# A change to a kernel

A Trainium2 kernel in raw Bass. Each change is traced through the code before it is run; then its result is given, and at the end why.

## The inputs

The reference program's inputs, by name, type and shape:

~~~text
x: float32 [4, 1024, 256]
ctx_1024: float32 [4, 77, 256]
L0_ffn_gate_w: float32 [16, 256]
L0_ffn_gate_b: float32 [16]
L0_ffn_We1: float32 [16, 256, 128]
L0_ffn_be1: float32 [16, 128]
L0_ffn_We2: float32 [16, 128, 256]
L0_ffn_be2: float32 [16, 256]
L0_ffn_We3: float32 [16, 256, 128]
L0_ffn_be3: float32 [16, 128]
L0_ffn_ws1: float32 [256, 256]
L0_ffn_bs1: float32 [256]
L0_ffn_ws2: float32 [256, 256]
L0_ffn_bs2: float32 [256]
L0_ffn_ws3: float32 [256, 256]
L0_ffn_bs3: float32 [256]
~~~

## The kernel

This version passes the check below. Parts that the changes do not touch are left out, as marked.

~~~python
import concourse.bass as bass
from concourse import mybir
ALU = mybir.AluOpType
ACT = mybir.ActivationFunctionType
AX = mybir.AxisListType
F32 = mybir.dt.float32
BF16 = mybir.dt.bfloat16
I32 = mybir.dt.int32
P = 128
QUAD = 32
B, S, D = 4, 1024, 256
CTX = 77
KC = D // P
CH = S // QUAD
W = CH + 1
CUT = 16
PARTS = ((0, CUT), (CUT, 40), (40, CTX))
NT = CTX + QUAD - 1
MASK_CUTS = (72, 36, 12, 0)
MASK_HALF = 36
TILES = B * S // P
TOK = B * S
E = 16
G = 4
I = 128
MS = 2
SLOT_TILES = (2 * TOK + E * (P - 1)) // P
SPARE_TILES = 16
RG = TOK + P
ROW = D + 2
WD = D + 2
XW = D + E + 1
XM = D + E
DUMP = 2 * TOK
BIG = 1e30
TINY = 1.2e-38
EPS = 1e-5
ROUND = 1.5 * 2.0 ** 23
GT = 8
LAG = 2
EARLY = 5
CONSTS = 10
def build(nc, x, ctx, gate_w, gate_b, we1, be1, we2, be2, we3, be3, ws1, bs1, ws2, bs2, ws3, bs3, out):
    def sb(name, shape, dt=F32):
        return nc.alloc_sbuf_tensor(name, shape, dt)
    def ps(name, shape, dt=F32):
        return nc.alloc_psum_tensor(name, shape, dt)
    def sem(name):
        return nc.alloc_semaphore(name)
    cost_skew = nc.dram_tensor("cost_skew", (P, NT * W), F32, kind="Internal").ap()
    mask_skew = nc.dram_tensor("mask_skew", (P, NT * CH), BF16, kind="Internal").ap()
    slot_rows = nc.dram_tensor("slot_rows", (E * RG + SPARE_TILES * P, ROW), F32, kind="Internal").ap()
    results = nc.dram_tensor("results", (DUMP, D), F32, kind="Internal").ap()
    top = [(nc.sbuf_base + 63) // 64 * 64]
    def size(shape, dt):
        n = 2 if dt is BF16 else 4
        for k in shape[1:]:
            n *= k
        return (n + 31) // 32 * 32
    def place(name, shape, dt=F32, at=None):
        cursor = top if at is None else at
        off = cursor[0]
        cursor[0] = off + size(shape, dt)
        assert cursor[0] <= nc.sbuf_usable_end, (name, cursor[0])
        return nc.alloc_sbuf_tensor_at(name, shape, dt, offset=off)
# ... lines 66 to 75 left out
    xk = place("xk", [P, TILES, XW])
# ... lines 77 to 88 left out
    before = place("before", [P, P], BF16)
    onesb = place("onesb", [P, P], BF16)
# ... lines 91 to 108 left out
    R = place("R", [P, NT + 1, W])
    m_at = top[0]
    M = place("M", [P, NT, W])
# ... lines 112 to 114 left out
    F = place("F", [P, NT, W])
    v_at = top[0]
    V = place("V", [P, NT + 1, W], BF16)
# ... lines 118 to 120 left out
    A = place("A", [P, NT + 1, W], BF16)
# ... lines 122 to 127 left out
    ctx_parts = place("ctx_parts", [CTX, 3, B, XW], BF16)
# ... lines 129 to 188 left out
    back += [place(f"back{g}", [P, 4, 2, D], at=cursor) for g in range(4, 8)]
    psT = [[ps(f"psT{h}{c}", [P, 4, P]) for c in range(KC)] for h in range(2)]
    psD = [ps(f"psD{h}", [P, 4, P]) for h in range(2)]
    psC = [ps(f"psC{i}", [P, 512]) for i in range(2)]
    psA = [psC[c][:, 0:B * CTX] for c in range(KC)]
    psM = psD[1][:, :, :].rearrange("p a b -> p (a b)")[:, 0:B * CTX]
    psS = psC[0][:, 384:384 + CTX]
    psG = psC[0][:, 464:464 + E]
    psW = psD[0][:, 0, 0:KC * E].rearrange("p (c e) -> p c e", c=KC)
    psQ = psC[1][0:CTX, 0:B * E].rearrange("i (b e) -> i b e", b=B)
    psL = psD[0][:, :, :].rearrange("p a b -> p (a b)").rearrange("p (t e) -> p t e", e=E)
    psR = psD[1][:, :, :].rearrange("p a b -> p (a b)").rearrange("p (t e) -> p t e", e=E)
    psN = psC[0][:, 0:E]
    psB = psC[1][:, 0:D]
    psX = [psD[h][:, 0:2, :].rearrange("p a b -> p (a b)") for h in range(2)]
    psH = [psT[0][h][:, 0:2, :].rearrange("p a b -> p (a b)") for h in range(2)]
    psY = [psT[1][h][:, 0:2, :].rearrange("p a b -> p (a b)") for h in range(2)]
    psZ = [[psT[1][j][:, :, :].rearrange("p a b -> p (a b)") for j in range(2)], [psC[j][:, :] for j in range(2)]]
    def z_bank(g, j):
        return psZ[0 if g < 2 else 1][j]
    w13f = w13[:, :, :, :].rearrange("p c e i -> p (c e i)")
    w2f = w2[:, :, :].rearrange("p e d -> p (e d)")
    b2f = b2[:, :, :].rearrange("p e d -> p (e d)")
    def live(i, c):
        return not isinstance(i, int) or 0 <= 8 * i + c < SLOT_TILES
    def head(i, c):
        return isinstance(i, int) and 8 * i + c < 0
    def load_expert(eng, regs, i, c):
        eng.reg_load(regs[c % 4], etab[0:1, bass.ds(8 * i + c, 1)])
    def expert(eng, regs, c):
        return eng.snap(regs[c % 4], min_val=0, max_val=(E - 1) * WD)
    LOOPS = (SLOT_TILES - 16) // 8
    def pipeline(eng, step):
        for c in range(-1, 15):
            step(0, c)
        with eng.Fori(1, LOOPS + 1) as i:
            for c in range(7, 15):
                step(i, c)
        for c in range(8 * LOOPS + 15, SLOT_TILES + 3):
            step(0, c)
# ... lines 229 to 261 left out
    mask_turned = sem("mask_turned")
    maskT_ready = sem("maskT_ready")
    maskT_act = sem("maskT_act")
    parts_ready = sem("parts_ready")
    x_nat = sem("x_nat")
    gathered = sem("gathered")
    x2_ready = sem("x2_ready")
# ... lines 269 to 280 left out
    x2T_ready = sem("x2T_ready")
# ... lines 282 to 308 left out
    x_gate_ready = sem("x_gate_ready")
# ... lines 310 to 341 left out
    with nc.Block() as block:
        @block.sync
        def _(sp):
# ... lines 345 to 387 left out
            for g in range(4):
                sp.dma_start(xk[:, 8 * g:8 * g + 8, 0:D], xn_dram[:, 8 * g:8 * g + 8, :]).then_inc(x_nat, 16)
            def read_rows(lo, hi):
                for b in range(B):
                    src = bass.AP(tensor=mask_skew.tensor, offset=(b * QUAD * NT + lo) * CH,
                                  ap=[[(NT + 1) * CH, QUAD], [1, (hi - lo) * CH]])
                    sp.dma_start(maskU[QUAD * b:QUAD * b + QUAD, lo:hi, :].rearrange("p i w -> p (i w)"),
                                 src).then_inc(mask_in, 16)
# ... lines 396 to 411 left out
            def load_slots(i, u):
                sp.reg_load(sp_row[u % 4], rowtab[0:1, bass.ds(8 * i + u, 1)])
                at = sp.snap(sp_row[u % 4], min_val=0, max_val=E * RG + (SPARE_TILES - 1) * P)
                sp.dma_start(xs[:, u, :], slot_rows[bass.ds(at, P), :]).then_inc(xs_loaded[u], 16)
            def load_later(i, u):
                sp.wait_ge(x_turned, 8 * i + u - 7)
                sp.wait_ge(id_copied, 8 * i + u - 7)
                load_slots(i, u)
# ... lines 420 to 436 left out
            def load_results(g):
                sp.dma_start(back[g][:, :, :, :], results_in[:, 4 * g:4 * g + 4, :, :]).then_inc(tail_in[g], 16)
# ... lines 439 to 444 left out
            for g in range(8):
                sp.wait_ge(combined, g + 1)
                sp.dma_start(out_nat[:, 4 * g:4 * g + 4, :], xk[:, 4 * g:4 * g + 4, 0:D]).then_inc(out_done, 16)
            for u in range(8):
                sp.wait_ge(res_out[u], 16 * len(range(u, SLOT_TILES, 8)))
            sp.wait_ge(out_done, 16 * 8)
        @block.gpsimd
        def _(pool):
# ... lines 453 to 461 left out
            pool.memset(bs2_rows[:, :], 0.0).then_inc(bs2_zeroed, 1)
            pool.memset(onesb[:, :], 1.0).then_inc(pool_step, 1)
            pool.memset(before[:, :], 1.0).then_inc(pool_step, 1)
            pool.memset(low_e[:, :, :], TINY).then_inc(pool_step, 1)
# ... lines 466 to 470 left out
            pool.iota(rev_e[:, :], [[-1, E]], base=E, channel_multiplier=0,
                      allow_small_or_imprecise_dtypes=True).then_inc(const_ready, 1)
            pool.iota(lanes[:, :], [[-1, 8]], base=7, channel_multiplier=0,
                      allow_small_or_imprecise_dtypes=True).then_inc(const_ready, 1)
            pool.iota(first_row[:, :], [[RG, E]], base=0, channel_multiplier=0,
                      allow_small_or_imprecise_dtypes=True).then_inc(const_ready, 1)
            for n, (lo, each) in enumerate(((0, TOK // (P // 2)), (P // 2, P // (P // 2)))):
                pool.wait_ge(const_ready, 7 + n)
                pool.iota(base_e[lo:lo + P // 2, :], [[each, E]], base=0, channel_multiplier=0,
                          allow_small_or_imprecise_dtypes=True).then_inc(const_ready, 1)
            pool.wait_ge(const_ready, 9)
            pool.iota(ids[:, :], [[2, TILES]], base=0, channel_multiplier=2 * TILES,
                      allow_small_or_imprecise_dtypes=True).then_inc(const_ready, 1)
            pool.memset(fill[:, 0:D], 0.0).then_inc(fill_ready, 1)
            pool.iota(fill[:, D:ROW], [[1, 2]], base=DUMP, channel_multiplier=1,
                      allow_small_or_imprecise_dtypes=True).then_inc(fill_ready, 1)
            pool.wait_ge(ctx_loaded, 16)
            pool.tensor_copy(ctx_rest[:, :, :], ctx_sb[:, :, :])
            pool.tensor_copy(ctx_parts[:, 0, :, 0:D], ctx_sb[:, :, :]).then_inc(split_step, 1)
            pool.wait_ge(split_step, 1)
            pool.tensor_tensor(ctx_rest[:, :, :], ctx_rest[:, :, :], ctx_parts[:, 0, :, 0:D],
                               ALU.subtract).then_inc(split_step, 1)
            pool.wait_ge(split_step, 2)
            pool.tensor_copy(ctx_parts[:, 1, :, 0:D], ctx_rest[:, :, :]).then_inc(split_step, 1)
            pool.wait_ge(split_step, 3)
            pool.tensor_tensor(ctx_rest[:, :, :], ctx_rest[:, :, :], ctx_parts[:, 1, :, 0:D],
                               ALU.subtract).then_inc(split_step, 1)
            pool.wait_ge(split_step, 4)
            pool.tensor_copy(ctx_parts[:, 2, :, 0:D], ctx_rest[:, :, :]).then_inc(split_step, 1)
            pool.wait_ge(split_step, 5)
            pool.wait_ge(ctx_gate_read, 1)
            left, whole = ctx_rest[:, :, 0:E + 1], ctx_sb[:, :, 0:E + 1]
            pool.tensor_copy(left, whole)
            pool.tensor_copy(ctx_parts[:, 0, :, D:XW], whole).then_inc(split_step, 1)
            for part in range(2):
                pool.wait_ge(split_step, 6 + 2 * part)
                pool.tensor_tensor(left, left, ctx_parts[:, part, :, D:XW], ALU.subtract).then_inc(split_step, 1)
                pool.wait_ge(split_step, 7 + 2 * part)
                ins = pool.tensor_copy(ctx_parts[:, part + 1, :, D:XW], left)
                if part == 0:
                    ins.then_inc(split_step, 1)
            ins.then_inc(parts_ready, 2)
            pool.wait_ge(mask_turned, 4)
            pool.iota(tile_no[:, :], [[1, SLOT_TILES]], base=0, channel_multiplier=0,
                      allow_small_or_imprecise_dtypes=True).then_inc(tables_ready, 1)
            pool.wait_ge(tables_ready, 1)
            pool.iota(tile_row[:, :], [[P, SLOT_TILES]], base=0, channel_multiplier=1,
                      allow_small_or_imprecise_dtypes=True).then_inc(tables_ready, 1)
            for T in range(TILES):
                pool.wait_ge(routed, T // GT + 1)
# ... lines 521 to 525 left out
            def send(i, u):
                pool.wait_ge(y_read, 8 * i + u + 1)
                pool.sem_inc(passed, 1)
                pool.indirect_dma_start(
                    out=results, out_offset=bass.IndirectOffsetOnAxis(ap=idx[:, u:u + 1], axis=0),
                    in_=ys[:, u % 4, :], in_offset=None, bounds_check=DUMP - 1,
                    oob_is_err=False).then_inc(res_out[u], 16)
# ... lines 533 to 538 left out
        def _(act):
# ... lines 540 to 548 left out
            def copy_turned(n):
                act.wait_ge(turned, n + 1)
                if n >= 2:
                    act.wait_ge(dist_ready, n - 1)
                for c in range(KC):
                    ins = act.activation(xT[:, n % 2, c, :, :], psT[n % 2][c][:, :, :], ACT.Copy)
                ins.then_inc(xT_act, 1)
            def inverse_std(h):
                s = slice(CH // 2 * h, CH // 2 * (h + 1))
                act.wait_ge(var_ready, h + 1)
                act.activation(sm[:, 3, s], sm[:, 2, s], ACT.Ln).then_inc(log_ready, 1)
                act.wait_ge(log_ready, h + 1)
                act.activation(sm[:, 1, s], sm[:, 3, s], ACT.Exp, scale=-0.5).then_inc(std_ready, 1)
            def scaled(n):
                act.wait_ge(dist_ready, n + 1)
                act.wait_ge(norm_ready, n // 4 + 1)
                for k in range(4 * n, 4 * n + 4):
                    ins = act.activation(cost[:, :, 1 + k], psD[n % 2][:, k % 4, 0:CTX], ACT.Identity,
                                         scale=sm[:, 1, k:k + 1], bias=sm[:, 9, k:k + 1])
                ins.then_inc(dist_act, 1)
# ... lines 569 to 605 left out
            act.wait_ge(x_gated, 8)
            act.activation(xk[:, :, D:XM], psL, ACT.Copy).then_inc(x_gate_ready, 1)
            for T in range(TILES):
                if T >= 2:
                    act.wait_ge(x_mean_step, T - 1)
                act.activation(psC[0][:, T % 2 * D:T % 2 * D + D], xk[:, T, 0:D], ACT.Copy, scale=-1.0 / D,
                               accum_out=xk[:, T, XM:XW]).then_inc(x_mean_step, 1)
            act.wait_ge(bs2_loaded, 16)
            act.wait_ge(bs2_zeroed, 1)
# ... lines 615 to 621 left out
            act.activation(bs2_rows[2 * QUAD:2 * QUAD + 1, :], psB[2 * QUAD:2 * QUAD + 1, :],
                           ACT.Copy).then_inc(bs2_split, 1)
            act.wait_ge(mask_turned, 4)
            for b in range(B):
                for q in (1, 3):
                    src = psT[q // 2][q % 2][0:CTX, :, :].rearrange("p a b -> p (a b)").bitcast(BF16)
                    src = src.rearrange("i (k p) -> i p k", k=8)
                    ins = act.activation(maskT[:, QUAD * b:QUAD * b + QUAD, 8 * q:8 * q + 8],
                                         src[:, QUAD * b:QUAD * b + QUAD, :], ACT.Copy)
                ins.then_inc(maskT_act, 1)
            act.wait_ge(const_ready, CONSTS)
            act.activation(stage[:, :, D:D + 1], ids[:, :].unsqueeze(2), ACT.Copy).then_inc(ids_staged, 1)
            def turned2(n):
                act.wait_ge(x2_turned, n + 1)
                lo = n % 2 * 2 * P
                act.activation(x2T[:, n // 2, :, lo:lo + 2 * P],
                               psD[0][:, :, :].rearrange("p (c u) t -> p c (u t)", c=KC),
                               ACT.Copy).then_inc(x2T_ready, 1)
            def stage_tile(T):
                act.activation(stage[:, T, 0:D], xk[:, T, 0:D], ACT.Identity, scale=sm[:, 1, T:T + 1],
                               bias=sm[:, 4, T:T + 1]).then_inc(staged, 1)
            def exponentials(g):
                act.wait_ge(shifted, g + 1)
                act.activation(orig[:, GT * g:GT * g + GT, :], t1[:, :, :], ACT.Exp).then_inc(expd, 1)
            def shared_silu_half(g, m):
                act.wait_ge(h_ready, 2 * g + m + 1)
                if g >= 2:
                    act.wait_ge(z_ready, 2 * (g - 1))
                act.activation(silu[:, g % 2, m, :], psT[m][0][:, :, :].rearrange("p a b -> p (a b)"), ACT.Silu,
                               bias=sb1[:, m:m + 1]).then_inc(silu_ready, 1)
            def squares(*Ts):
                for T in Ts:
                    if T >= TILES:
                        continue
                    act.wait_ge(x2_ready, T + 1)
                    if T >= 2:
                        act.wait_ge(squared2, T - 1)
                    act.activation(square[:, T % 2, :], xk[:, T, 0:D], ACT.Square, bias=xk[:, T, XM:XW],
                                   accum_out=sm[:, 2, T:T + 1]).then_inc(squared2, 1)
# ... lines 661 to 715 left out
        def _(pe):
# ... lines 717 to 727 left out
            def centre():
                pe.wait_ge(ctxT_ready, KC)
                for c in range(KC):
                    mm = pe.matmul(psM, mean_w[:, :], ctxT[:, c, :, :].rearrange("p b i -> p (b i)"),
                                   start=(c == 0), stop=(c == KC - 1))
                mm.then_inc(mean_spread, 1)
                pe.wait_ge(squares_ready, KC)
                for b in range(B):
                    for c in range(KC):
                        mm = pe.matmul(psS[QUAD * b:QUAD * b + QUAD, :], ones[:, :], ctx_sq[:, c, b, :],
                                       start=(c == 0), stop=(c == KC - 1))
                mm.then_inc(aa_spread, 1)
            def warm_up(n):
                for _ in range(n):
                    pe.matmul(psT[1][1][:, :, :].rearrange("p a b -> p (a b)"), onesb[:, :],
                              onesb[:, :].unsqueeze(1).to_broadcast([P, 4, P]), start=True, stop=True)
            def turn(n):
                h = n % 2
                pe.wait_ge(x_loaded[n // 2], 16)
                if n >= 2:
                    pe.wait_ge(xT_act, n - 1)
                for c in range(KC):
                    for k in range(4):
                        mm = pe.transpose(psT[h][c][:, k, :], xc[:, 4 * n + k, c * P:(c + 1) * P], ident[:, :])
                mm.then_inc(turned, 1)
            def distances(n):
# ... lines 754 to 783 left out
            def turn_nat(n):
                if n >= 2:
                    pe.wait_ge(nat_copied, n - 1)
                for c in range(KC):
                    for k in range(4):
                        mm = pe.transpose(psT[n % 2][c][:, k, :], xk[:, 4 * n + k, c * P:(c + 1) * P], ident[:, :])
                mm.then_inc(nat_turned, 1)
            def gate(n):
                pe.wait_ge(nat_copied, n + 1)
                for k in range(4):
                    for c in range(KC):
                        mm = pe.matmul(psL[:, 4 * n + k, :], xT[:, n % 2, c, k, :], gwT[:, c, :],
                                       start=(c == 0), stop=(c == KC - 1))
                mm.then_inc(x_gated, 1)
# ... lines 798 to 809 left out
            pe.wait_ge(bs2_step, 1)
            pe.matmul(psB, ident[:, :], bs2b[:, :], start=True, stop=False)
            pe.matmul(psB, minus[:, :], bs2_part[:, 0, :], start=False, stop=True).then_inc(bs2_left, 1)
            pe.wait_ge(bs2_step, 2)
            pe.matmul(psB, ident[:, :], bs2b[:, :], start=True, stop=False)
            pe.matmul(psB, minus[:, :], bs2_part[:, 0, :], start=False, stop=False)
            pe.matmul(psB, minus[:, :], bs2_part[:, 1, :], start=False, stop=True).then_inc(bs2_left, 1)
            pe.wait_ge(const_ready, CONSTS)
            pe.wait_ge(nat_copied, 8)
            pe.wait_ge(mask_ready, len(MASK_CUTS))
            warm_up(16)
            pe.wait_ge(mask_in, 2 * 16 * B)
            for q in range(4):
                dst = psT[q // 2][q % 2][0:CTX, :, :].rearrange("p a b -> p (a b)").bitcast(BF16)
                for k in range(8):
                    mm = pe.transpose(dst[:, k * P:(k + 1) * P], maskU[:, :, 8 * q + k], identb[:, :])
                mm.then_inc(mask_turned, 1)
            def gather(T):
                if T % GT == 0:
                    pe.wait_ge(maskT_ready, T // GT + 1)
                    pe.wait_ge(maskT_act, T // GT + 1)
                if T >= 2:
                    pe.wait_ge(x2_ready, T - 1)
                b, j = T // 8, T % 8
                lhs = maskT[:, 32 * b + 4 * j:32 * b + 4 * j + 4, :].rearrange("i p k -> i (p k)")
                for part in range(3):
                    mm = pe.matmul(psC[T % 2][:, 0:XW], lhs, ctx_parts[:, part, b, :], start=(part == 0), stop=(part == 2))
                mm.then_inc(gathered, 1)
            def turn2(n):
                pe.wait_ge(staged, 2 * n + 2)
                if n:
                    pe.wait_ge(x2T_ready, n)
                else:
                    pe.wait_ge(x_gate_ready, 1)
                for u in range(2):
                    for c in range(KC):
                        mm = pe.transpose(psD[0][:, 2 * c + u, :], stage[:, 2 * n + u, c * P:(c + 1) * P], ident[:, :])
                mm.then_inc(x2_turned, 1)
            def ranks(g):
                pe.wait_ge(oh_ready, g + 1)
                out_ = psR[:, GT * g:GT * g + GT, :]
                pe.matmul(out_, before[:, :], ohb[:, GT * g:GT * g + GT, :], start=True, stop=False)
                pe.matmul(out_, onesb[:, :], base_e[:, :].unsqueeze(1).to_broadcast([P, GT, E]), start=False, stop=False)
                if g:
                    pe.matmul(out_, onesb[:, :], prevb[:, g, :].unsqueeze(1).to_broadcast([P, GT, E]),
                              start=False, stop=False)
                for t in range(GT - 1):
                    later = GT - 1 - t
                    mm = pe.matmul(psR[:, GT * g + t + 1:GT * g + GT, :], onesb[:, :],
                                   ohb[:, GT * g + t, :].unsqueeze(1).to_broadcast([P, later, E]),
                                   start=False, stop=(t == GT - 2))
                mm.then_inc(ranked, 1)
            def shared_h_part(g, m, w):
                if w == 0:
                    if g == 0:
                        pe.wait_ge(maskT_ready, B)
                        pe.wait_ge(maskT_act, B)
                    elif m == 0 or g > 2:
                        pe.wait_ge(act_ready, 2 * g - 1 + m)
                    else:
                        pe.wait_ge(z_used, 2 * g)
                    pe.wait_ge(x2T_ready, 2 * g + 2)
                for c in range(KC):
                    mm = pe.matmul(psT[m][w][:, :, :].rearrange("p a b -> p (a b)"),
# ... lines 874 to 877 left out
            def shared_h(g, m):
                for w in range(2):
                    shared_h_part(g, m, w)
            def shared_z_tile(g, j, u):
                if j == u == 0:
                    pe.wait_ge(act_ready, 2 * g + 2)
                if u == 0:
                    if g == 2:
                        pe.wait_ge(x2_ready, TILES)
                        pe.wait_ge(fill_rows_ready, 2)
                    elif g > 2:
                        pe.wait_ge(z_used, 2 * (g - 1) + j + 1)
                z = z_bank(g, j)[:, u * D:(u + 1) * D]
                pe.matmul(z, onesb[0:3 * QUAD, :], bs2_rows[0:3 * QUAD, :], start=True, stop=False)
                for m in range(MS):
                    mm = pe.matmul(z, silu[:, g % 2, m, (2 * j + u) * P:(2 * j + u + 1) * P], sw2[:, m, :],
# ... lines 894 to 896 left out
            def shared_z(g):
                for j in range(2):
                    for u in range(2):
                        shared_z_tile(g, j, u)
            pe.wait_ge(parts_ready, 3)
            pe.wait_ge(shared_small, 96)
            pe.wait_ge(bs2_split, 1)
            pe.wait_ge(x_mean_step, TILES)
            for T in range(GT + 5):
                gather(T)
            warm_up(6)
            for n in range(3):
                turn2(n)
                warm_up((4, 4, 0)[n])
            ranks(0)
            turn2(3)
            for T in range(GT + 5, 2 * GT + 2):
                gather(T)
            warm_up(8)
            for g in range(1, TILES // GT):
                n = GT * (g + 1)
                more = n < TILES
                if g >= 2:
                    shared_z(g - 2)
                if more:
                    gather(n + 2)
                    gather(n + 3)
                if g == 1:
                    warm_up(4)
                for pair in range(GT // 2):
                    turn2(GT // 2 * g + pair)
                    shared_h_part(g - 1, pair // 2, pair % 2)
                    if pair == 1 and more:
                        gather(n + 4)
                ranks(g)
                for T in range(n + 5, min(n + GT + 2, TILES)):
                    gather(T)
            pe.wait_ge(totals_ready, 1)
            pe.wait_ge(x2_ready, TILES)
            pe.matmul(psN, onesb[:, :], prevb[:, TILES // GT, :], start=True, stop=True).then_inc(counted, 1)
            pe.wait_ge(x2T_ready, TILES // 2)
            for g in range(TILES // GT - 1, EARLY):
                shared_h(g, 0)
                shared_z(g - 1)
                shared_h(g, 1)
            shared_z(EARLY - 1)
            pe_expert = [pe.alloc_register(f"pe_expert{u}") for u in range(4)]
            def pe_step_of(i, c):
                q = 8 * i + c
                if live(i, c + 1):
                    r = c + 1
# ... lines 948 to 966 left out
                if live(i, c - 2):
# ... lines 968 to 971 left out
                    pe.matmul(psY[c % 2], hgT[:, (c - 2) % 4, :], w2f[:, bass.ds(e, D)],
                              start=True, stop=True).then_inc(y_done, 1)
            pe.wait_ge(etab_ready, 1)
            pe.wait_ge(expert_weights_loaded, 112)
# ... lines 976 to 985 left out
        def _(dve):
            done = [0]
            def link(ins):
                done[0] += 1
                ins.then_inc(dve_step, 1)
                dve.wait_ge(dve_step, done[0])
            def start(ins):
                done[0] += 1
                ins.then_inc(dve_step, 1)
            def settle():
                dve.wait_ge(dve_step, done[0])
            def variance(s, ready):
                me, m2e, mo, m2o = (stats[:, s, i] for i in (1, 2, 4, 5))
                dve.tensor_tensor(sm[:, 6, s], m2e, m2o, ALU.add)
                link(dve.tensor_tensor(sm[:, 5, s], me, mo, ALU.subtract))
                link(dve.tensor_tensor(sm[:, 5, s], sm[:, 5, s], sm[:, 5, s], ALU.mult))
                link(dve.scalar_tensor_tensor(out=sm[:, 6, s], in0=sm[:, 5, s], scalar=D / 4.0, in1=sm[:, 6, s],
                                              op0=ALU.mult, op1=ALU.add))
                dve.tensor_scalar(sm[:, 2, s], sm[:, 6, s], 1.0 / D, EPS, ALU.mult, ALU.add).then_inc(ready, 1)
            def half(h):
                return slice(CH // 2 * h, CH // 2 * (h + 1))
            def statistics(g):
                dve.wait_ge(x_loaded[g], 16)
                for k in range(8 * g, 8 * g + 8):
                    ins = dve.bn_stats(stats[:, k, :], xc[:, k, :])
                start(ins)
            def inverse_root(s, row=2):
                v, r, t = sm[:, row, s], sm[:, 1, s], sm[:, 8, s]
                link(dve.tensor_tensor(t, r, r, ALU.mult))
                link(dve.tensor_tensor(t, t, v, ALU.mult))
                link(dve.tensor_scalar(t, t, -0.5, 1.5, ALU.mult, ALU.add))
                link(dve.tensor_tensor(r, r, t, ALU.mult))
            def norms(h):
                s = half(h)
                r, t = sm[:, 1, s], sm[:, 8, s]
                dve.wait_ge(std_ready, h + 1)
                inverse_root(s)
                link(dve.tensor_tensor(t, r, r, ALU.mult))
                dve.tensor_tensor(sm[:, 9, s], sm[:, 6, s], t, ALU.mult).then_inc(norm_ready, 1)
            def squared(n):
                dve.wait_ge(dist_ready, n + 1)
                dve.wait_ge(norm_ready, n // 4 + 1)
                for k in range(4 * n, 4 * n + 4):
                    ins = dve.tensor_scalar(cost[:, :, 1 + k], psD[n % 2][:, k % 4, 0:CTX], sm[:, 1, k:k + 1],
                                            sm[:, 9, k:k + 1], ALU.mult, ALU.add)
                ins.then_inc(dist_dve, 1)
# ... lines 1032 to 1061 left out
            def clip(part):
                lo, hi = PARTS[part]
                c = cost[:, lo:hi, 1:W]
                ins = dve.tensor_tensor(c, c, aa_row[:, lo:hi].unsqueeze(2).to_broadcast([P, hi - lo, CH]), ALU.add)
                if part == 0:
                    link(ins)
                    ins = dve.tensor_scalar(c, c, 0.0, None, ALU.max)
                ins.then_inc(clipped, 1)
            def refine(part):
                lo, hi = PARTS[part]
                c, r, d, i = (m[:, lo:hi, 1:W] for m in (cost, root, rest, inv))
                if part == 0:
                    dve.wait_ge(clipped, 1)
                dve.wait_ge(inverted, part + 1)
                link(dve.tensor_tensor(r, c, i, ALU.mult))
                link(dve.scalar_tensor_tensor(out=d, in0=r, scalar=-0.5, in1=i, op0=ALU.mult, op1=ALU.mult))
                dve.scalar_tensor_tensor(out=c, in0=d, scalar=1.5, in1=r, op0=ALU.add,
                                         op1=ALU.mult).then_inc(cost_ready[part], 1)
# ... lines 1080 to 1092 left out
            def left_wins(t):
                dve.tensor_tensor(M[:, t, 1:W], R[:, t + 1, 0:CH], M[:, t, 1:W], ALU.is_lt)
# ... lines 1095 to 1114 left out
            def flags(t):
                return dve.scalar_tensor_tensor(out=cst[:, t, 0:CH], in0=F[:, t, 1:W], scalar=0.5, in1=M[:, t, 1:W],
                                                op0=ALU.mult, op1=ALU.max)
            left = list(range(1, QUAD)) + [0]
            link(flags(NT - 1))
            def rev(tns, t):
                return bass.AP(tensor=tns, offset=t * W + CH, ap=[[tns.shape[1] * W, P], [-1, W]])
            def path(t):
                return dve.scalar_tensor_tensor(out=mask[:, t, :], in0=V[:, t, 1:W], scalar=1.0,
                                                in1=A[:, t + 1, 0:CH], op0=ALU.is_ge, op1=ALU.subtract)
# ... lines 1125 to 1130 left out
                if t:
                    dve.stream_shuffle(A[:, t, CH:W], V[:, t, 0:1], left)
                    start(dve.scalar_tensor_tensor(out=A[:, t, 0:CH], in0=cst[:, t, 0:CH], scalar=0.5,
                                                   in1=V[:, t, 0:CH], op0=ALU.mult, op1=ALU.is_lt))
                ins = path(t)
                if t:
                    settle()
                if t in MASK_CUTS:
                    ins.then_inc(mask_ready, 1)
            dve.wait_ge(mask_turned, 4)
            for b in range(B):
                for q in (0, 2):
                    src = psT[q // 2][q % 2][0:CTX, :, :].rearrange("p a b -> p (a b)").bitcast(BF16)
                    src = src.rearrange("i (k p) -> i p k", k=8)
                    ins = dve.tensor_copy(maskT[:, QUAD * b:QUAD * b + QUAD, 8 * q:8 * q + 8],
                                          src[:, QUAD * b:QUAD * b + QUAD, :])
                ins.then_inc(maskT_ready, 1)
            def take(*Ts):
                for T in Ts:
                    if T >= TILES:
                        continue
                    dve.wait_ge(gathered, T + 1)
                    dve.tensor_tensor(xk[:, T, :], psC[T % 2][:, 0:XW], xk[:, T, :], ALU.add).then_inc(x2_ready, 1)
            def shared_act_half(g, m):
                dve.wait_ge(silu_ready, 2 * g + m + 1)
                dve.scalar_tensor_tensor(out=silu[:, g % 2, m, :],
                                         in0=psT[m][1][:, :, :].rearrange("p a b -> p (a b)"),
                                         scalar=sb3[:, m:m + 1], in1=silu[:, g % 2, m, :],
                                         op0=ALU.add, op1=ALU.mult).then_inc(act_ready, 1)
            def shared_act(g):
                for m in range(MS):
                    shared_act_half(g, m)
            def shared_add(g):
                for j in range(2):
                    n = 2 * g + j
                    dve.wait_ge(z_ready, n + 1)
                    pair = xk[:, 2 * n:2 * n + 2, 0:D]
                    dve.tensor_tensor(pair, z_bank(g, j).rearrange("p (t d) -> p t d", t=2), pair,
                                      ALU.add).then_inc(z_used, 1)
            def over_e(ap):
                return ap.unsqueeze(2).to_broadcast([P, GT, E])
            def line(a):
                return a[:, :, :].rearrange("p t e -> p (t e)")
            def select(g):
                s = slice(GT * g, GT * g + GT)
                po = orig[:, s, :]
                HE = GT * E
                dve.wait_ge(expd, g + 1)
                link(dve.tensor_reduce(r2[:, :], po, AX.X, ALU.add))
                link(dve.reciprocal(r2[:, :], r2[:, :]))
                link(dve.tensor_tensor(po, po, over_e(r2[:, :]), ALU.mult))
                link(dve.tensor_tensor(score[:, :, :], po, gb[:, :].unsqueeze(1).to_broadcast([P, GT, E]), ALU.add))
                pr = score[:, :, :].rearrange("p t (h two) -> p (t h) two", two=2)
                hi, lo = (line(a)[:, 0:HE // 2] for a in (t1, t2))
                dve.tensor_tensor(hi, pr[:, :, 0], pr[:, :, 1], ALU.max)
                link(dve.tensor_tensor(lo, pr[:, :, 0], pr[:, :, 1], ALU.min))
                hi2, lo2 = (a.rearrange("p (g two) -> p g two", two=2) for a in (hi, lo))
                gsf, gkf, gpf = (line(a) for a in (gs, gk, gp))
                dve.tensor_tensor(gsf, hi2[:, :, 0], hi2[:, :, 1], ALU.max)
                dve.tensor_tensor(gkf, hi2[:, :, 0], hi2[:, :, 1], ALU.min)
                link(dve.tensor_tensor(gpf, lo2[:, :, 0], lo2[:, :, 1], ALU.max))
                link(dve.tensor_tensor(gkf, gkf, gpf, ALU.max))
                link(dve.tensor_tensor(gsf, gsf, gkf, ALU.add))
                sq = [P, GT, G, G]
                other = gs[:, :, :].unsqueeze(2).to_broadcast(sq)
                own = gs[:, :, :].unsqueeze(3).to_broadcast(sq)
                v4 = t1[:, :, :].rearrange("p t (g h) -> p t g h", g=G)
                low4 = low_e[:, :, :].unsqueeze(1).to_broadcast(sq)
                link(dve.tensor_tensor(v4, own, other, ALU.subtract))
                link(dve.tensor_tensor(v4, v4, low4, ALU.is_lt))
                link(dve.tensor_reduce(gk[:, :, :], v4, AX.X, ALU.add))
                link(dve.tensor_scalar(gpf, gkf, 1.5, -BIG, ALU.is_ge, ALU.mult))
                sc4, t34 = (a[:, :, :].rearrange("p t (g h) -> p (t g) h", g=G) for a in (score, t3))
                g4 = [P, GT * G, E // G]
                link(dve.tensor_tensor(t34, sc4, gpf.unsqueeze(2).to_broadcast(g4), ALU.add))
                rev = rev_e[:, :].unsqueeze(1).to_broadcast([P, GT, E])
                for w in range(2):
                    link(dve.tensor_reduce(r1[:, :], t3[:, :, :], AX.X, ALU.max))
                    link(dve.tensor_tensor(t1[:, :, :], t3[:, :, :], over_e(r1[:, :]), ALU.is_equal))
                    link(dve.tensor_tensor(t1[:, :, :], t1[:, :, :], rev, ALU.mult))
                    link(dve.tensor_reduce(r1[:, :], t1[:, :, :], AX.X, ALU.max))
                    link(dve.tensor_tensor(oh[:, w, s, :], t1[:, :, :], over_e(r1[:, :]), ALU.is_equal))
                    if w == 0:
                        link(dve.scalar_tensor_tensor(out=t3[:, :, :], in0=oh[:, w, s, :], scalar=-4.0 * BIG,
                                                      in1=t3[:, :, :], op0=ALU.mult, op1=ALU.add))
                dve.tensor_tensor(ohb[:, s, :], oh[:, 0, s, :], oh[:, 1, s, :], ALU.add).then_inc(oh_ready, 1)
            def count(g):
                dve.wait_ge(oh_ready, g + 1)
                link(dve.tensor_reduce(t2[:, 0, :], ohb[:, GT * g:GT * g + GT, :].rearrange("p t e -> p e t"), AX.X,
                                       ALU.add))
                if g == 0:
                    dve.tensor_copy(prevb[:, 1, :], t2[:, 0, :])
                else:
                    ins = dve.tensor_tensor(prevb[:, g + 1, :], t2[:, 0, :], prevb[:, g, :], ALU.add)
                    if g == TILES // GT - 1:
                        ins.then_inc(totals_ready, 1)
            def weigh(g):
                s = slice(GT * g, GT * g + GT)
                link(dve.tensor_tensor(prod_w[:, :, :, :], orig[:, s, :].unsqueeze(1).to_broadcast([P, 2, GT, E]),
                                       oh[:, :, s, :], ALU.mult))
                return dve.tensor_reduce(wt[:, :, s], prod_w[:, :, :, :], AX.X, ALU.add)
            def place_rows(g):
                s = slice(GT * g, GT * g + GT)
                two = [P, 2, GT, E]
                dve.wait_ge(ranked, g + 1)
                link(dve.tensor_tensor(prod_s[:, :, :, :], psR[:, s, :].unsqueeze(1).to_broadcast(two), oh[:, :, s, :],
                                       ALU.mult))
                link(dve.tensor_reduce(slotf[:, :, :], prod_s[:, :, :, :], AX.X, ALU.add))
                if g == 0:
                    dve.wait_ge(ids_staged, 1)
                dve.tensor_copy(stage[:, s, D + 1:ROW], slotf[:, 0, :].unsqueeze(2))
                dve.tensor_copy(slot[:, :, s], slotf[:, :, :]).then_inc(routed, 1)
            dve.wait_ge(shared_small, 96)
            dve.wait_ge(const_ready, CONSTS)
            dve.wait_ge(x_nat, 64)
            dve.wait_ge(x_gate_ready, 1)
            dve.wait_ge(x_mean_step, TILES)
            take(*range(GT))
            for g in range(TILES // GT):
                s = slice(GT * g, GT * g + GT)
                n = GT * (g + 1)
                take(n)
                dve.wait_ge(squared2, n)
                dve.tensor_scalar(sm[:, 6, s], sm[:, 2, s], 1.0 / D, EPS, ALU.mult, ALU.add)
                take(n + 1)
                dve.wait_ge(std2_ready, g + 1)
                inverse_root(s, 6)
                start(dve.tensor_tensor(t1[:, :, :], xk[:, s, D:XM], over_e(sm[:, 1, s]), ALU.mult))
                dve.tensor_tensor(sm[:, 4, s], xk[:, s, XM], sm[:, 1, s], ALU.mult).then_inc(norm2_ready, 1)
                settle()
                link(dve.tensor_reduce(r1[:, :], t1[:, :, :], AX.X, ALU.max))
                dve.tensor_tensor(t1[:, :, :], t1[:, :, :], over_e(r1[:, :]), ALU.subtract).then_inc(shifted, 1)
                take(n + 2)
                if g >= 2:
                    shared_add(g - 2)
                select(g)
                count(g)
                if g:
                    weigh(g - 1)
                take(n + 3, n + 4)
                place_rows(g)
                take(n + 5, n + 6)
                if 0 < g < TILES // GT - 1:
                    shared_act_half(g - 1, 0)
                    take(n + 7)
                    shared_act_half(g - 1, 1)
                else:
                    take(n + 7)
            dve.wait_ge(counted, 1)
            dve.tensor_tensor(fill_row[:, :], psN, first_row[:, :], ALU.add).then_inc(fill_rows_ready, 1)
            start(dve.tensor_scalar(te[:, :], psN, (P - 1) / 2.0, 1.0 / P, ALU.add, ALU.mult))
            settle()
            dve.memset(one_e[:, :], 1.0).then_inc(fill_rows_ready, 1)
            link(dve.tensor_scalar(te[:, :], te[:, :], ROUND, None, ALU.add))
            link(dve.tensor_scalar(te[:, :], te[:, :], -ROUND, None, ALU.add))
            dve.tensor_scalar(jump[:, :], te[:, :], -float(P), float(RG), ALU.mult, ALU.add)
            link(dve.tensor_tensor_scan(tend[:, :], one_e[:, :], te[:, :], 0.0, ALU.mult, ALU.add))
            shared_act_half(TILES // GT - 2, 0)
            link(weigh(TILES // GT - 1))
            sq = [P, SLOT_TILES, E]
            dve.wait_ge(tables_ready, 2)
            link(dve.tensor_tensor(passed_e[:, :, :], tend[:, :].unsqueeze(1).to_broadcast(sq),
                                   tile_no[:, :].unsqueeze(2).to_broadcast(sq), ALU.is_le))
            shared_act_half(TILES // GT - 2, 1)
            start(dve.tensor_tensor(jumps[:, :, :], passed_e[:, :, :], jump[:, :].unsqueeze(1).to_broadcast(sq), ALU.mult))
            shared_act_half(TILES // GT - 1, 0)
            link(dve.tensor_reduce(tmp[:, 0:SLOT_TILES], passed_e[:, :, :], AX.X, ALU.add))
            shared_add(TILES // GT - 2)
            dve.tensor_scalar(etab[:, :], tmp[:, 0:SLOT_TILES], float(E - 1), float(WD), ALU.min, ALU.mult)
            shared_act_half(TILES // GT - 1, 1)
            link(dve.tensor_reduce(rowf[:, :], jumps[:, :, :], AX.X, ALU.add))
            link(dve.tensor_tensor(rowf[:, :], rowf[:, :], tile_row[:, :], ALU.add))
            dve.tensor_copy(rowtab[:, :], rowf[:, :]).then_inc(etab_ready, 1)
# ... lines 1304 to 1306 left out
            for g in range(TILES // GT, EARLY):
                shared_act_half(g, 0)
                shared_add(g - 1)
                shared_act_half(g, 1)
            shared_add(EARLY - 1)
            dve_expert = [dve.alloc_register(f"dve_expert{u}") for u in range(4)]
# ... lines 1313 to 1345 left out
            def combine(g):
                dve.wait_ge(tail_in[g], 16)
                dve.wait_ge(z_used, 2 * g + 2)
                for w in range(2):
                    for T in range(4 * g, 4 * g + 4):
                        ins = dve.scalar_tensor_tensor(out=xk[:, T, 0:D], in0=back[g][:, T % 4, w, :],
                                                       scalar=wt[:, w, T:T + 1], in1=xk[:, T, 0:D],
                                                       op0=ALU.mult, op1=ALU.add)
                    if w == 0:
                        link(ins)
                ins.then_inc(combined, 1)
# ... lines 1357 to 1373 left out
def kernel(**inputs):
# ... lines 1375 to 1382 left out
    for name in names:
        a = _np.ascontiguousarray(inputs[name])
        arrays[f"in_{name}"] = a
        args.append(nc.dram_tensor(f"in_{name}", a.shape, _mybir.dt.from_np(a.dtype), kind="ExternalInput").ap())
    out = nc.dram_tensor("out_0", (4, 1024, 256), _mybir.dt.float32, kind="ExternalOutput").ap()
# ... lines 1388 to 1391 left out
~~~

## The check

Each version is built for the chip and then run in the instruction-level simulator with its race detector on. The run must end, and the outputs must be finite and agree with the reference within bounds. A version can fail by a data race, a semaphore race, a deadlock, NaN or inf, wrong values, a read of memory that it has not written, or a refusal by the build. The simulator fills memory that was never written with NaN and refuses most reads of bytes that still belong to an earlier tile. The race detector takes semaphore waits and drains, with what follows from them, as order. Queue order serves between TensorE's matmuls and transposes, except in the row-tile case below; on another engine it does not order a compute instruction's write after an earlier compute instruction's read, whatever the distance. It also counts as data races, when nothing orders them, two engines on one PSUM bank and 32-partition quadrant, reads included; two matmuls from different row tiles of one tiling mode into one bank and quadrant; and two Pool instructions in which different Q7 cores both read or both write the same 16 partitions, the cores being counted from each operand's start partition. A wait on an engine's compute instruction covers its earlier compute instructions. Most reads of SBUF or PSUM bytes last written under another tensor's name are refused, padding included.

## Change 1, to the kernel above

~~~diff
--- before.py
+++ after.py
@@ -204,6 +204,9 @@
     psH = [psT[0][h][:, 0:2, :].rearrange("p a b -> p (a b)") for h in range(2)]
     psY = [psT[1][h][:, 0:2, :].rearrange("p a b -> p (a b)") for h in range(2)]
     psZ = [[psT[1][j][:, :, :].rearrange("p a b -> p (a b)") for j in range(2)], [psC[j][:, :] for j in range(2)]]
+    spare = [psD[h][:, :, :].rearrange("p a b -> p (a b)") for h in range(2)]
+    def gather_bank(T):
+        return ((psC[0], psC[1], spare[0], spare[1])[T % 4] if T < GT else psC[T % 2])[:, 0:XW]
     def z_bank(g, j):
         return psZ[0 if g < 2 else 1][j]
     w13f = w13[:, :, :, :].rearrange("p c e i -> p (c e i)")
@@ -737,10 +740,13 @@
                         mm = pe.matmul(psS[QUAD * b:QUAD * b + QUAD, :], ones[:, :], ctx_sq[:, c, b, :],
                                        start=(c == 0), stop=(c == KC - 1))
                 mm.then_inc(aa_spread, 1)
-            def warm_up(n):
+            def warm_up(n, bank=psT[1][1]):
                 for _ in range(n):
-                    pe.matmul(psT[1][1][:, :, :].rearrange("p a b -> p (a b)"), onesb[:, :],
+                    pe.matmul(bank[:, :, :].rearrange("p a b -> p (a b)"), onesb[:, :],
                               onesb[:, :].unsqueeze(1).to_broadcast([P, 4, P]), start=True, stop=True)
+            def warm_beside(n):
+                for _ in range(n):
+                    pe.matmul(spare[1][:, 512 - P:512], onesb[:, :], onesb[:, :], start=True, stop=True)
             def turn(n):
                 h = n % 2
                 pe.wait_ge(x_loaded[n // 2], 16)
@@ -824,23 +830,26 @@
                 for k in range(8):
                     mm = pe.transpose(dst[:, k * P:(k + 1) * P], maskU[:, :, 8 * q + k], identb[:, :])
                 mm.then_inc(mask_turned, 1)
+            warm_up(6, psD[1])
             def gather(T):
                 if T % GT == 0:
                     pe.wait_ge(maskT_ready, T // GT + 1)
                     pe.wait_ge(maskT_act, T // GT + 1)
-                if T >= 2:
+                if T == 2:
+                    pe.wait_ge(x_gate_ready, 1)
+                if T >= GT:
                     pe.wait_ge(x2_ready, T - 1)
+                elif T >= 4:
+                    pe.wait_ge(x2_ready, T - 3)
                 b, j = T // 8, T % 8
                 lhs = maskT[:, 32 * b + 4 * j:32 * b + 4 * j + 4, :].rearrange("i p k -> i (p k)")
                 for part in range(3):
-                    mm = pe.matmul(psC[T % 2][:, 0:XW], lhs, ctx_parts[:, part, b, :], start=(part == 0), stop=(part == 2))
+                    mm = pe.matmul(gather_bank(T), lhs, ctx_parts[:, part, b, :], start=(part == 0), stop=(part == 2))
                 mm.then_inc(gathered, 1)
             def turn2(n):
                 pe.wait_ge(staged, 2 * n + 2)
                 if n:
                     pe.wait_ge(x2T_ready, n)
-                else:
-                    pe.wait_ge(x_gate_ready, 1)
                 for u in range(2):
                     for c in range(KC):
                         mm = pe.transpose(psD[0][:, 2 * c + u, :], stage[:, 2 * n + u, c * P:(c + 1) * P], ident[:, :])
@@ -904,14 +913,18 @@
             pe.wait_ge(x_mean_step, TILES)
             for T in range(GT + 5):
                 gather(T)
-            warm_up(6)
+                if 3 <= T < GT:
+                    warm_beside(2)
+            warm_up(6, psD[1])
             for n in range(3):
                 turn2(n)
-                warm_up((4, 4, 0)[n])
+                warm_up((4, 4, 0)[n], psD[1])
             ranks(0)
             turn2(3)
             for T in range(GT + 5, 2 * GT + 2):
                 gather(T)
+            pe.wait_ge(maskT_ready, B)
+            pe.wait_ge(maskT_act, B)
             warm_up(8)
             for g in range(1, TILES // GT):
                 n = GT * (g + 1)
@@ -931,10 +944,14 @@
                 ranks(g)
                 for T in range(n + 5, min(n + GT + 2, TILES)):
                     gather(T)
+                    if g == 2:
+                        pe.wait_ge(x2T_ready, n // 2)
+                        warm_up(3, psD[0])
             pe.wait_ge(totals_ready, 1)
             pe.wait_ge(x2_ready, TILES)
             pe.matmul(psN, onesb[:, :], prevb[:, TILES // GT, :], start=True, stop=True).then_inc(counted, 1)
             pe.wait_ge(x2T_ready, TILES // 2)
+            warm_up(4, psD[0])
             for g in range(TILES // GT - 1, EARLY):
                 shared_h(g, 0)
                 shared_z(g - 1)
@@ -1137,20 +1154,21 @@
                     settle()
                 if t in MASK_CUTS:
                     ins.then_inc(mask_ready, 1)
-            dve.wait_ge(mask_turned, 4)
-            for b in range(B):
+            def turned_mask(b):
                 for q in (0, 2):
                     src = psT[q // 2][q % 2][0:CTX, :, :].rearrange("p a b -> p (a b)").bitcast(BF16)
                     src = src.rearrange("i (k p) -> i p k", k=8)
                     ins = dve.tensor_copy(maskT[:, QUAD * b:QUAD * b + QUAD, 8 * q:8 * q + 8],
                                           src[:, QUAD * b:QUAD * b + QUAD, :])
                 ins.then_inc(maskT_ready, 1)
+            dve.wait_ge(mask_turned, 4)
+            turned_mask(0)
             def take(*Ts):
                 for T in Ts:
                     if T >= TILES:
                         continue
                     dve.wait_ge(gathered, T + 1)
-                    dve.tensor_tensor(xk[:, T, :], psC[T % 2][:, 0:XW], xk[:, T, :], ALU.add).then_inc(x2_ready, 1)
+                    dve.tensor_tensor(xk[:, T, :], gather_bank(T), xk[:, T, :], ALU.add).then_inc(x2_ready, 1)
             def shared_act_half(g, m):
                 dve.wait_ge(silu_ready, 2 * g + m + 1)
                 dve.scalar_tensor_tensor(out=silu[:, g % 2, m, :],
@@ -1246,6 +1264,7 @@
             dve.wait_ge(x_gate_ready, 1)
             dve.wait_ge(x_mean_step, TILES)
             take(*range(GT))
+            turned_mask(1)
             for g in range(TILES // GT):
                 s = slice(GT * g, GT * g + GT)
                 n = GT * (g + 1)
@@ -1261,21 +1280,26 @@
                 link(dve.tensor_reduce(r1[:, :], t1[:, :, :], AX.X, ALU.max))
                 dve.tensor_tensor(t1[:, :, :], t1[:, :, :], over_e(r1[:, :]), ALU.subtract).then_inc(shifted, 1)
                 take(n + 2)
+                select(g)
+                count(g)
                 if g >= 2:
                     shared_add(g - 2)
-                select(g)
-                count(g)
+                take(n + 3, n + 4)
+                if g == TILES // GT - 1:
+                    shared_act_half(g - 1, 0)
+                place_rows(g)
+                if g == 0:
+                    turned_mask(2)
                 if g:
-                    weigh(g - 1)
-                take(n + 3, n + 4)
-                place_rows(g)
+                    shared_act_half(g - 1, 1 if n == TILES else 0)
                 take(n + 5, n + 6)
                 if 0 < g < TILES // GT - 1:
-                    shared_act_half(g - 1, 0)
-                    take(n + 7)
                     shared_act_half(g - 1, 1)
+                take(n + 7)
+                if g == 0:
+                    turned_mask(3)
                 else:
-                    take(n + 7)
+                    weigh(g - 1)
             dve.wait_ge(counted, 1)
             dve.tensor_tensor(fill_row[:, :], psN, first_row[:, :], ALU.add).then_inc(fill_rows_ready, 1)
             start(dve.tensor_scalar(te[:, :], psN, (P - 1) / 2.0, 1.0 / P, ALU.add, ALU.mult))
@@ -1285,13 +1309,11 @@
             link(dve.tensor_scalar(te[:, :], te[:, :], -ROUND, None, ALU.add))
             dve.tensor_scalar(jump[:, :], te[:, :], -float(P), float(RG), ALU.mult, ALU.add)
             link(dve.tensor_tensor_scan(tend[:, :], one_e[:, :], te[:, :], 0.0, ALU.mult, ALU.add))
-            shared_act_half(TILES // GT - 2, 0)
             link(weigh(TILES // GT - 1))
             sq = [P, SLOT_TILES, E]
             dve.wait_ge(tables_ready, 2)
             link(dve.tensor_tensor(passed_e[:, :, :], tend[:, :].unsqueeze(1).to_broadcast(sq),
                                    tile_no[:, :].unsqueeze(2).to_broadcast(sq), ALU.is_le))
-            shared_act_half(TILES // GT - 2, 1)
             start(dve.tensor_tensor(jumps[:, :, :], passed_e[:, :, :], jump[:, :].unsqueeze(1).to_broadcast(sq), ALU.mult))
             shared_act_half(TILES // GT - 1, 0)
             link(dve.tensor_reduce(tmp[:, 0:SLOT_TILES], passed_e[:, :, :], AX.X, ALU.add))
~~~

### Trace

1. Hunks, in order.
 - Names: `spare[h]` is another view of the `psD[h]` bank. `gather_bank(T)` gives psC[0], psC[1], psD[0], psD[1] by T % 4 for T < 8, and psC[T % 2] after.
 - PE helpers: `warm_up` takes a bank. The new `warm_beside(n)` writes columns 384..511 of psD[1].
 - PE before the gathers: `warm_up(6, psD[1])` follows the mask transposes. `gather` has new x2_ready waits and takes over the x_gate_ready wait from `turn2(0)`.
 - PE first gathers: `warm_beside(2)` follows T = 3..7. Later warm-ups move to psD[1], and waits for maskT_ready and maskT_act = 4 precede `warm_up(8)`.
 - PE loop tail: `warm_up(3, psD[0])` after x2T_ready for g = 2, and `warm_up(4, psD[0])` before the shared tail.
 - DVE: `turned_mask(b)` is split into four points. `take` reads `gather_bank(T)`. `shared_add`, `shared_act_half` and `weigh` are reordered, and two later `shared_act_half` calls go.

2. `warm_up(6, psD[1])` before the gathers. Could ACT or DVE still read distances from psD[1]? PE has passed `pe.wait_ge(mask_ready, len(MASK_CUTS))`. That comes from the path stage on DVE, which needs all costs, and the costs need both engines' distance reads. The middle of that chain is partly left out, but the data dependence is visible. No printed line shows an opening here.

3. Gather banks by hand.
 - T=0 and T=1 use psC after `x_mean_step >= TILES`.
 - T=2 uses psD[0], whose last reader is the ACT copy of psL, and waits for x_gate_ready 1.
 - T=3 uses psD[1].
 - T=4 reuses psC[0] and waits x2_ready 1, so take(0) is done. T=5 waits 2, T=6 waits 3 and T=7 waits 4, each the take that used the same bank.
 - T=8 reuses psC[0] from T=4 and waits 7, above the 5 it needs. T=9 waits 8, above 6.
 The output of 273 fp32 columns fits one 512-column bank. The reuse counts of the gathers themselves are right.

4. `warm_beside` at T=3. Is psD[1] free of another engine when it runs?
 - PE issues `gather(3)`, whose last matmul raises gathered to 4, and goes on at once with two matmuls into `spare[1][:, 512 - P:512]`, which is psD[1] columns 384..511, all 128 partitions.
 - DVE in `take(3)` does `dve.wait_ge(gathered, T + 1)`, that is 4, then reads `gather_bank(3)` = psD[1] columns 0..272, all partitions.
 - Before those two matmuls PE has waited on nothing that take(3) raises: the last waits are x_gate_ready and the earlier ones. DVE has waited on nothing the two matmuls raise, because `warm_beside` has no `then_inc`.
 So a TensorE write and a VectorE read share one bank and all four quadrants unordered. The columns are disjoint, but the Trainium skill's page on PSUM says a collision goes by bank × quadrant, disjoint columns included, and that it raises an error and spoils reads. The race check counts the same thing.

5. The other trips. After T=4 PE has only x2_ready >= 1, after T=5 only 2, and after T=6 only 3, while take(3) raises 4. The warm matmuls of T=4, 5 and 6 are therefore unordered with take(3) as well. Gather(7) waits for 4, which closes take(3), but `warm_beside` after T=7 again writes psD[1] beside take(7), released by gathered 8. Does any line close T=3? The next wait on take(3) is the one in gather(7), after the fact. The fault stands on every schedule, as far as a detector of order is concerned.

6. Could `start=True` in `warm_beside` also spoil sums? It clears the written bits of the bank, but each gather's three matmuls have ended before it, and gather(7) starts with its own `start=True`. Data of columns 0..272 is untouched.

7. `warm_up(6, psD[1])` after gather(12): gather(12) waited for x2_ready 11, so takes 3 and 7 are finished. The warm-ups around `turn2` precede `ranks(0)`, whose first matmul starts psR afresh. `turn2(0)` writes psD[0] after take(6) by the same count, and x_gate_ready was already met at T=2. These are in order.

8. Split mask copies. gather(8) waits maskT_ready 2, from `turned_mask(1)` after takes 0..7, which need only gathers 0..7. gather(16) waits 3, from `turned_mask(2)` after `place_rows(0)`, which needs `ranks(0)`, issued before gather(13). gather(17) waits x2_ready 16, from take(15), which precedes `turned_mask(3)`. PE then waits for 4 before `warm_up(8)` writes psT[1][1]; all warm-ups issued earlier in this stretch use psD[1]. No cycle, and the psT sources stay untouched until read.

9. Reordered DVE work.
 - At g=3 PE starts `shared_z(1)`, which needs act_ready 4, from the halves of g=2 on DVE. These now follow `place_rows(2)` and exist.
 - `shared_h_part(2, 1, 0)` waits z_used 4, from `shared_add(1)`, now after `select(3)` and `count(3)`; neither of those needs PE's later parts.
 - `shared_act_half(2, 0)` before `place_rows(3)` needs h_ready 5, issued in pairs 0 and 1. Half 1 follows `place_rows(3)`, whose `ranks(3)` follows pair 3.
 - The removed tail calls for index 2 are the two moved into g=3, so act_ready still counts once each.
 The ACT loop that raises silu_ready is left out, and no cycle appears in the printed lines.

10. `weigh(g - 1)` moved to the end of the trip reads orig and oh of slice g-1, which select(g) does not overwrite. Its results are needed only by `combine`.

11. The psD[0] warm-ups. For g=2, n=24: the wait is x2T_ready 12, and turn2(11) is the last one issued, so ACT's reads are finished. The later `warm_up(4, psD[0])` follows x2T_ready 16. Both are closed.

12. Weighing: gather reuse, mask splitting and the DVE order hold on the printed lines. The one fault is `warm_beside` in psD[1] beside DVE's take(3), and take(7) after it. It is met early in the gathers and involves no value or count error. The forecast is an unordered pair of accesses in one PSUM bank, reported as a data race.

Verdict before the run: it fails with a data race (chance of passing: 6 in 100).

### Result

The version failed with a data race.

~~~text
PsumBankConflict: PSUM bank conflict (core 0): DVE READ(psD1) and the earlier PE WRITE(psD1) both use PSUM bank 5, partitions 0-31, and nothing orders them: the earlier instruction is PE instruction #561 and engine DVE is only synchronized with PE instructions through #549.
Prior Instruction I-3083 :  PE Matmult out=[dt.float32@psD1_set+384:[[512, 128], [1, 128]]] in=[dt.bfloat16@onesb_71_set:[[128, 128], [1, 128]], dt.bfloat16@onesb_71_set:[[128, 128], [1, 128]]] start_tensor_calc=True stop_tensor_calc=True tile_size=(128, 128) tile_position=(0, 0) 
Current Instruction I-6037 : DVE TensorTensor wait:S[gathered]>=4 out=[dt.float32@xk_58_set+819:[[8736, 128], [1, 273]]] in=[dt.float32@psD1_set:[[512, 128], [1, 273]], dt.float32@xk_58_set+819:[[8736, 128], [1, 273]]] op=AluOpType.add  update:S[x2_ready]++1
~~~

## Trying a fix

Step 4 found it: PE #561, the write to `psD1` from column 384, is a `warm_beside` matmul; DVE, synchronized through #549, reads the bank in take(3). Steps 4 and 5 extend this to take(7). Each warm matmul needs the next gather's bank, after that bank's last take.

~~~diff
--- before.py
+++ after.py
@@ -745,7 +745,8 @@
                     pe.matmul(bank[:, :, :].rearrange("p a b -> p (a b)"), onesb[:, :],
                               onesb[:, :].unsqueeze(1).to_broadcast([P, 4, P]), start=True, stop=True)
-            def warm_beside(n):
+            def warm_beside(T, n):
+                pe.wait_ge(x2_ready, T - 2)
                 for _ in range(n):
-                    pe.matmul(spare[1][:, 512 - P:512], onesb[:, :], onesb[:, :], start=True, stop=True)
+                    pe.matmul(gather_bank(T + 1)[:, 0:P], onesb[:, :], onesb[:, :], start=True, stop=True)
             def turn(n):
                 h = n % 2
@@ -915,5 +916,5 @@
                 gather(T)
                 if 3 <= T < GT:
-                    warm_beside(2)
+                    warm_beside(T, 2)
             warm_up(6, psD[1])
             for n in range(3):
~~~

For T = 3 to 7 the wait counts 1 to 5 cover takes 0 to 4, the last readers of psC[0], psC[1], psD[0], psD[1] and psC[0]. Gather(T + 1) then starts with `start=True` and overwrites the warm columns. The waits are no stronger than those of the following gathers, so they add no cycle. The remaining risk is a hidden fault in the reordered tail, whose ACT side is left out; passing is likely. Chance of passing: 87 in 100.

The patched version passed the check.

The pass confirms the cure: the warm matmuls now follow, by a wait, the last take on the bank that they write, and take(3) and take(7) stand alone in psD[1]; it was not run on a chip. Given up: they can no longer fill PE's wait for take(T - 3), and only after T = 7 do they still precede a longer wait. Inside `gather`, after its own wait, is another place for them.

## Why change 1 failed

The rule is on the Trainium skill's PSUM page and in the check: two engines in one bank and quadrant conflict, disjoint columns included. Before the change `warm_up` wrote only psT[1][1], while every take read psC[T % 2], so no filler matmul shared a bank with a take.

A chip is exposed too: where the accesses overlap, that page gives `PSUM_COLLISION` and wrong data for the reader. Not run on a chip.

The trace in hindsight. Step 4 decided it, and it holds. Step 5 holds as well: it extends the fault to the warm matmuls after T = 4, 5 and 6, and the reported write is likely one of those. Its second pair, beside take(7), was not reported by the run, which stopped at the first conflict; the patched version removes both conflicts.

The patched version keeps the four-bank gathers, the mask split, the DVE reordering and the later psD[0] and psD[1] warm-ups, so its pass supports steps 3 and 7 to 11 in the simulator. Step 2 rested partly on left-out distance lines and step 9 on the left-out ACT loop.

To carry over. When filler matmuls are added between real ones, list every access by another engine to the PSUM bank and quadrants that they write, and find what orders each one wholly before or wholly after the filler; disjoint columns of the bank give no protection.
